# A change to a kernel

A Trainium2 kernel in raw Bass. Each change is traced through the code before it is run; then its result is given, and at the end why.

## The inputs

From the reference program:

~~~python
kernel_name = 'mk_xattn_seq_d4_seqx_r4_62b66b'
~~~

The reference program's inputs, by name, type and shape:

~~~text
x: float32 [4, 512, 256]
ctx_768: float32 [4, 64, 192]
L0_xattn_pre_w1: float32 [192, 256]
L0_xattn_pre_w2: float32 [256, 256]
L0_xattn_norm_w: float32 [4, 256]
L0_xattn_in_proj_w: float32 [4, 1024, 256]
L0_xattn_conv_w: float32 [4, 512, 4]
L0_xattn_conv_b: float32 [4, 512]
L0_xattn_x_proj_w: float32 [4, 48, 512]
L0_xattn_dt_proj_w: float32 [4, 512, 16]
L0_xattn_dt_proj_b: float32 [4, 512]
L0_xattn_A_log: float32 [4, 512, 16]
L0_xattn_D_param: float32 [4, 512]
L0_xattn_out_proj_w: float32 [4, 256, 512]
L0_xattn_final_norm_w: float32 [256]
L1_xattn_ln1_w: float32 [256]
L1_xattn_ln1_b: float32 [256]
L1_xattn_ln2_w: float32 [256]
L1_xattn_ln2_b: float32 [256]
L1_xattn_ln3_w: float32 [256]
L1_xattn_ln3_b: float32 [256]
L1_xattn_sa_qw: float32 [256, 256]
L1_xattn_sa_qb: float32 [256]
L1_xattn_sa_kw: float32 [256, 256]
L1_xattn_sa_kb: float32 [256]
L1_xattn_sa_vw: float32 [256, 256]
L1_xattn_sa_vb: float32 [256]
L1_xattn_sa_pw: float32 [256, 256]
L1_xattn_sa_pb: float32 [256]
L1_xattn_ca_qw: float32 [256, 256]
L1_xattn_ca_qb: float32 [256]
L1_xattn_ca_kw: float32 [256, 192]
L1_xattn_ca_kb: float32 [256]
L1_xattn_ca_vw: float32 [256, 192]
L1_xattn_ca_vb: float32 [256]
L1_xattn_ca_pw: float32 [256, 256]
L1_xattn_ca_pb: float32 [256]
L1_xattn_fc1_w: float32 [1024, 256]
L1_xattn_fc1_b: float32 [1024]
L1_xattn_fc2_w: float32 [256, 1024]
L1_xattn_fc2_b: float32 [256]
L2_xattn_wq1: float32 [256, 1024]
L2_xattn_wk1: float32 [256, 1024]
L2_xattn_wv1: float32 [256, 1024]
L2_xattn_wo1: float32 [1024, 256]
L2_xattn_g1: float32 [256]
L2_xattn_b1: float32 [256]
L2_xattn_wq2: float32 [256, 1024]
L2_xattn_wk2: float32 [192, 1024]
L2_xattn_wv2: float32 [192, 1024]
L2_xattn_wo2: float32 [1024, 256]
L2_xattn_g2: float32 [256]
L2_xattn_b2: float32 [256]
L2_xattn_w_ff: float32 [256, 2048]
L2_xattn_b_ff: float32 [2048]
L2_xattn_w_out: float32 [1024, 256]
L2_xattn_b_out: float32 [256]
L2_xattn_g3: float32 [256]
L2_xattn_b3: float32 [256]
L3_xattn_ln1_g: float32 [256]
L3_xattn_ln1_b: float32 [256]
L3_xattn_ln2_g: float32 [256]
L3_xattn_ln2_b: float32 [256]
L3_xattn_ln3_g: float32 [256]
L3_xattn_ln3_b: float32 [256]
L3_xattn_sa_wq: float32 [256, 1024]
L3_xattn_sa_wk: float32 [256, 1024]
L3_xattn_sa_wv: float32 [256, 1024]
L3_xattn_sa_wo: float32 [1024, 256]
L3_xattn_sa_bo: float32 [256]
L3_xattn_ca_wq: float32 [256, 1024]
L3_xattn_ca_wk: float32 [192, 1024]
L3_xattn_ca_wv: float32 [192, 1024]
L3_xattn_ca_wo: float32 [1024, 256]
L3_xattn_ca_bo: float32 [256]
L3_xattn_ff_w1: float32 [256, 2048]
L3_xattn_ff_b1: float32 [2048]
L3_xattn_ff_w2: float32 [1024, 256]
L3_xattn_ff_b2: float32 [256]
~~~

## The kernel

This version passes the check below. Parts that the changes do not touch are left out, as marked.

~~~python
import numpy as np
import concourse.bass as bass
from concourse import mybir
from contextlib import ExitStack
F32 = mybir.dt.float32
ALU = mybir.AluOpType
ACT = mybir.ActivationFunctionType
AX = mybir.AxisListType
P = 128
D = 256
KD = D // P
NB = 4
CTX = 192
EPS = 1e-5
START = 1
NPRE = 64
S0 = 512
T = NPRE + S0
# ... lines 19 to 22 left out
KI = DI // P
DS = 16
# ... lines 25 to 28 left out
SHRINK = 1.0 / (1.0 + EDGE)
# ... lines 30 to 36 left out
A_CB = A_CONV + KI * DC
A_DTB = A_CB + KI
# ... lines 39 to 47 left out
NDA = 4
# ... lines 49 to 65 left out
N_PREP = len(PREP_AT)
N_END = len(END_AT)
# ... lines 68 to 71 left out
def mamba_stack(nc, hT, IDENT, wa, wb, x_t, ctx_t, pre_w, ones, fin_norm):
    ctx = ExitStack()
    with ctx:
        def sb(name, shape, d=F32):
            return ctx.enter_context(nc.sbuf_tensor(name, shape, d))
# ... lines 77 to 79 left out
        def step(name):
            steps.append(sem(name))
            return steps[-1]
        WA = sb("WA", [P, A_COLS])
        WB = sb("WB", [P, B_COLS])
        ONES = sb("ONES", [P, P])
        FIN = sb("FIN", [P, KD])
        EPSC = sb("EPSC", [P, 1])
        SHRC = sb("SHRC", [P, 1])
        HN = sb("HN", [P, KD, T])
# ... lines 90 to 97 left out
        NEGA = sb("NEGA", [P, 2 * KI * DS])
# ... lines 99 to 101 left out
        DD = sb("DD", [P, 2, KI, P])
        DV = sb("DV", [P, NL, KI])
        BC = sb("BC", [P, NBB, 2, T])
        bc_rows = nc.dram_tensor("bc_rows", (2, NBC * T), F32, kind="Internal").ap()
        DA = sb("DA", [P, NDA, HC])
# ... lines 107 to 120 left out
        s_sq = step("s_sq")
        s_rstd = step("s_rstd")
        s_hn = step("s_hn")
# ... lines 124 to 145 left out
        s_dv = step("s_dv")
        s_ac = step("s_ac")
# ... lines 148 to 365 left out
                    def squares():
                        if end:
                            act.wait_ge(s_tail, START + n - 1)
                        if not scan:
                            act.wait_ge(s_pact, START + 2 * KD)
                            act.wait_ge(s_h, 64)
                        act.activation(HN[:, :, :], hT[:, :, bass.ds(hb, T)], ACT.Square).then_inc(s_sq, 1)
# ... lines 373 to 516 left out
                    def norm():
                        dve.wait_ge(s_rstd, START + nxt + 1)
                        dve.wait_ge(s_wa, 16 * nxt + 16)
                        for k in range(KD):
                            ins = dve.scalar_tensor_tensor(out=HN[:, k, :], in0=hT[:, k, bass.ds(hb, T)],
                                                           scalar=WA[:, A_NORM + k:A_NORM + k + 1],
                                                           in1=RSTD[:, :], op0=ALU.mult, op1=ALU.mult)
                        ins.then_inc(s_hn, 1)
# ... lines 525 to 586 left out
NT = 3
NH = 16
SC = 64
HD = 64
FF = 1024
KF = FF // P
QT = S0 // P
HP = NH // 2
NP = HP
NITS = NB * NP
NN = NITS * QT
HPT = (4, 2, 2)
GATED = (False, True, True)
# ... lines 600 to 605 stand in the diff
V_LNB = V_LNG + 3 * KD
V_BQ = V_LNB + 3 * KD
V_BK = V_BQ + 2 * NP
V_BV = V_BK + 2 * NP
V_BO = V_BV + 2 * NP
V_BF = V_BO + 2 * KD
V_BE = V_BF + 2 * KF
V_SCALE = V_BE + KD
# ... lines 614 to 619 stand in the diff
        tt, first, last = it // PPT[l], it % PPT[l] == 0, it % PPT[l] == PPT[l] - 1
        if last and tt + 1 < ALLT[l]:
# ... lines 622 to 627 stand in the diff
PJ = {}
for _l in range(NT):
    for _u in pj_uses(_l):
        PJ[(_l,) + _u] = len(PJ)
def transformer_layers(nc, hT, IDENT, vecs, whp, wo_d, wff_d, ctx_t, ones, out):
    ctx = ExitStack()
    with ctx:
        def sb(name, shape, d=F32):
            return ctx.enter_context(nc.sbuf_tensor(name, shape, d))
# ... lines 637 to 639 left out
        def step(name):
            steps.append(sem(name))
            return steps[-1]
        ONES = sb("ONES2", [P, P])
        EPSC = sb("EPSC2", [P, 1])
        VEC = sb("VEC", [P, 2, V_COLS])
        CTXD = sb("CTXD", [P, KD, NB, 2, SC])
# ... lines 647 to 653 stand in the diff
        VT = VP[:, 0:4096].rearrange("p (g r c) -> p g r c", g=2, r=QT)
        PT = VP[:, 4096:8192].rearrange("p (h t j q) -> p h t j q", h=2, t=QT, j=2)
# ... lines 656 to 665 left out
        GG = QK[:, 1024:2048].rearrange("p (n k) -> p n k", n=2)
        NMX = sb("NMX", [P, 4, 2])
# ... lines 668 to 676 stand in the diff
        def w_tile(l, x, t, k):
            if HPT[l] == 2:
                return W[:, t, k, x, :]
            return W[:, t * PPT[l], k, x, :]
# ... lines 681 to 699 left out
        s_w = sem("t_w")
        s_wo = [sem("t_wo0"), sem("t_wo1")]
# ... lines 702 to 707 stand in the diff
        s_rstd = step("t_rstd")
        s_hn = step("t_normed")
        s_pj = step("t_projected")
        s_pjf = step("t_projection_taken")
# ... lines 712 to 716 left out
        s_p = step("t_exps")
# ... lines 718 to 722 left out
        s_at = step("t_att")
# ... lines 724 to 737 left out
        s_ca = step("c_att")
# ... lines 739 to 744 left out
        s_dv = step("t_vector_steps")
        s_ac = step("t_scalar_steps")
# ... lines 747 to 758 stand in the diff
                for s in steps:
                    sp.sem_inc(s, START)
        with nc.Block() as block:
            @block.sync
            def _(sp):
                def load_w(l, c):
                    if c:
                        sp.wait_ge(s_pj, START + PJ[l, "k", ALLT[l] - 1] + 1)
                        sp.wait_ge(s_pj, START + PJ[l, "v", ALLT[l] - 1] + 1)
                    elif l:
                        sp.wait_ge(s_cs, START + SBASE[l])
                        sp.wait_ge(s_cq, START + TBASE[l])
                    i = (2 * l + c) * NP
                    sp.dma_start(W[:, :, :, :, :].rearrange("p n k x m -> p n (k x m)"),
                                 whp[i:i + NP, :, :].rearrange("n p c -> p n c")).then_inc(s_w, 16)
                def load_vec(l):
# ... lines 775 to 779 left out
                    for h in range(HPT[l]):
                        of = vecs[l, h % 2 * HD:h % 2 * HD + HW[l], V_BQ + h // 2:V_BO]
# ... lines 782 to 819 left out
                sp.dma_start(out[:, 1, :, :], xv[:, 1, :, :]).then_inc(s_out, 16)
                sp.wait_ge(s_out, 32)
            @block.gpsimd
            def _(pool):
                pool.memset(EPSC[:, :], EPS).then_inc(s_zero, 1)
# ... lines 825 to 855 stand in the diff
                        pe.wait_ge(s_pjf, START + PJ[l, kind, i])
                    def project(kind, tt):
                        b, t = tt // NTL[l], tt % NTL[l]
                        take(kind, tt)
                        pe.wait_ge(s_hn, START + 3 * l * NB + b + 1)
# ... lines 861 to 864 left out
                    def value_rows(pc):
                        b, g, r = pc // NTL[l], pc % NTL[l] // QT, pc % QT
                        take("v", pc)
                        pe.wait_ge(s_hn, START + 3 * l * NB + b + 1)
                        for k in range(KD):
                            mm = pe.matmul(as_rows(l, PS[:, B_J, :]), HN[:, k, b * S0 + r * P:b * S0 + (r + 1) * P], w_rows(l, g, k),
                                           start=(k == 0), stop=(k == KD - 1))
                        mm.then_inc(s_pj, 1)
# ... lines 873 to 883 left out
                    def turn(n):
                        ng = l * NN + n
                        for j in range(2):
                            pe.wait_ge(s_ps, START + 2 * ng + j + 1)
                            pe.wait_ge(s_pt, START + 2 * ng + j - 1 if ng else START)
                            for kt in range(QT):
                                mm = pe.transpose(PS[:, B_T + j, kt * P:(kt + 1) * P], PR[:, n % 3, j, kt * P:(kt + 1) * P],
                                                  IDENT[:, :])
                            mm.then_inc(s_tp, 1)
                    def values(it, half):
                        hh = 2 * it + half
                        tt, t = it // PPT[l], it // PPT[l] % NTL[l]
                        pe.wait_ge(s_pt, START + 2 * (l * NN + 2 * hh + 2))
                        pe.wait_ge(s_vn, START + TBASE[l] + tt // QT * QT + QT)
                        pe.wait_ge(s_at, START + TBASE[l] + tt)
                        for kt in range(QT):
                            for j in range(2):
                                r = row(l, it % NP, j)
                                c = t % QT * P + r
                                mm = pe.matmul(PS[r:r + HW[l], B_V, half * 256:(half + 1) * 256],
                                               VT[:, tt // QT % 2, kt, c:c + HW[l]], PT[:, hh % 2, kt, j, :],
                                               start=(kt == 0), stop=(kt == QT - 1), skip_group_check=True)
                        mm.then_inc(s_pv, 1)
                    def finish(b, m):
                        take("o", b * KD + m)
# ... lines 909 to 918 stand in the diff
                        value_rows(r)
                    project("q", 0)
# ... lines 921 to 923 left out
                    for it in range(NITS):
                        tt = it // PPT[l]
                        first, last = it % PPT[l] == 0, it % PPT[l] == PPT[l] - 1
                        for i in range(QT):
# ... lines 928 to 930 left out
                            if n + 2 < NN:
                                scores(n + 2)
                            if n:
# ... lines 934 to 953 stand in the diff
                        if i < NTL[l]:
                            for k, r in ((0, P), (1, CTX_C - P)):
                                mm = pe.matmul(PS[:, setup_bank(i), 0:NB * SC].rearrange("p (b s) -> p b s", b=NB),
# ... lines 957 to 963 left out
                def cross_attention(l):
                    wo = wo_of(l, 1)
# ... lines 966 to 981 left out
                    def turn(it):
                        e = l * NITS + it
                        pe.wait_ge(s_cp, START + e + 1)
                        pe.wait_ge(s_ctr, START + (e - 1 if it >= 2 else l * NITS))
                        for qt in range(QT):
                            mm = pe.transpose(PS[:, 4 + it % 2, qt * P:(qt + 1) * P], PB[:, it % 2, qt * P:(qt + 1) * P], IDENT[:, :])
                        mm.then_inc(s_ct, 1)
                    def values(it):
                        e, tt = l * NITS + it, it // PPT[l]
                        pe.wait_ge(s_ctr, START + e + 1)
                        if it % PPT[l] == 0:
                            pe.wait_ge(s_ca, START + TBASE[l] + (tt - 1 if tt >= 2 else 0))
                        pe.matmul(PS[:, 6 + tt % 2, :], VB[:, it // NP, it % NP, :], PTC[:, it % 2, :],
                                  start=(it % PPT[l] == 0), stop=(it % PPT[l] == PPT[l] - 1)).then_inc(s_co, 1)
# ... lines 996 to 1029 stand in the diff
                            for g in range(2) if GATED[l] else (0,):
                                c = (g * FF if GATED[l] else 0) + f * P
                                for k in range(KD):
                                    mm = pe.matmul(PS[:, 2 * (f % 2) + g, :], w1[:, k, c:c + P],
                                                   HN[:, k, b * S0:(b + 1) * S0], start=(k == 0), stop=(k == KD - 1))
                            mm.then_inc(s_fa, 1)
                        def second(f):
# ... lines 1037 to 1042 stand in the diff
                            mm.then_inc(s_fo if f == KF - 1 else s_f2, 1)
                        first(0)
                        for f in range(KF):
# ... lines 1046 to 1077 stand in the diff
                        act.wait_ge(s_pj, START + PJ[l, "k", tt] + 1)
                        act.wait_ge(s_sc, START + l * NN + max(tt - 1, 0) * PPT[l] * QT)
                        c = V_BK + t * PPT[l]
                        act.activation(K[:, tt % 2, :], PS[:, B_J, :], ACT.Identity, bias=VEC[:, l % 2, c:c + 1]).then_inc(s_k, 1)
                        act.wait_ge(s_k, START + TBASE[l] + tt + 1)
                        act.sem_inc(s_pjf, 1)
                    def value_rows(pc):
                        vg, r = pc // QT, pc % QT
                        act.wait_ge(s_pj, START + PJ[l, "v", pc] + 1)
                        act.wait_ge(s_pv, START + l * 2 * NITS + max(vg - 1, 0) * QT * PPT[l] * 2)
                        act.activation(VT[:, vg % 2, r, :], PS[:, B_J, :], ACT.Copy).then_inc(s_vn, 1)
                        act.wait_ge(s_vn, START + TBASE[l] + pc + 1)
                        act.sem_inc(s_pjf, 1)
                    def exps(n):
                        ng = l * NN + n
                        act.wait_ge(s_mx, START + ng + 1)
                        act.wait_ge(s_tp, START + 2 * (ng - 2) if n >= 3 else START)
                        for j in range(2):
                            act.activation(PR[:, n % 3, j, :], PS[:, B_S + 2 * (n % 2) + j, :], ACT.Exp,
                                           bias=NMX[:, n % 4, j:j + 1], accum_out=SUM[:, n % 4, j:j + 1]).then_inc(s_p, 1)
# ... lines 1098 to 1102 left out
                    for it in range(NITS):
                        tt = it // PPT[l]
                        first, last = it % PPT[l] == 0, it % PPT[l] == PPT[l] - 1
                        for i in range(QT):
                            n = it * QT + i
                            if last and tt + 1 < ALLT[l] and i == 1:
# ... lines 1109 to 1116 stand in the diff
                        act.wait_ge(s_cs, START + SBASE[l] + i + 1)
                        src = PS[:, setup_bank(i), :]
                        if i < NTL[l]:
                            for h in range(HPT[l]):
                                r, p, j = slice(h * HW[l], (h + 1) * HW[l]), i * PPT[l] + h // 2, h % 2
                                c = V_BK + NP + i * PPT[l]
                                ins = act.activation(KB[r, p, :, j * SC:(j + 1) * SC],
                                                     src[r, 0:NB * SC].rearrange("p (b s) -> p b s", b=NB), ACT.Identity,
                                                     bias=VEC[r, l % 2, c:c + 1])
                        else:
                            g, b = (i - NTL[l]) // NB, (i - NTL[l]) % NB
                            for j in range(2):
                                r = slice(j * SC, (j + 1) * SC)
                                for q in range(PPT[l]):
# ... lines 1131 to 1133 left out
                                    ins = act.activation(to[:, g * QT:(g + 1) * QT, q, h * HW[l]:(h + 1) * HW[l]], of, ACT.Copy)
                        ins.then_inc(s_cse, 1)
                def cross_attention(l):
# ... lines 1137 to 1139 left out
                    def turned(it):
                        e = l * NITS + it
                        act.wait_ge(s_ct, START + e + 1)
                        act.wait_ge(s_co, START + (e - 1 if it >= 2 else l * NITS))
                        act.activation(PTC[:, it % 2, :], PS[:, 4 + it % 2, :], ACT.Copy).then_inc(s_ctr, 1)
                    def output(it):
# ... lines 1146 to 1167 stand in the diff
                                act.wait_ge(s_fm, START + (it * KF + f - 1 if f >= 2 else it * KF))
                                act.activation(GE[:, f % 2, :], PS[:, 2 * (f % 2) + 1, :], ACT.Gelu,
                                               bias=VEC[:, l % 2, c:c + 1]).then_inc(s_fg, 1)
                            else:
                                act.wait_ge(s_f2, START + (it * (KF - 1) + f - 1 if f >= 2 else it * (KF - 1)))
                                if f < 2:
# ... lines 1174 to 1190 stand in the diff
            def _(dve):
                dve.wait_ge(s_zero, START + 1)
                def pack(l, c):
                    dve.wait_ge(s_w, 16 * (2 * l + c + 1))
                    w6 = W[:, :, :, :, :].rearrange("p (t q) k x m -> p t q k x m", q=2)
                    for i, (q, of, to) in enumerate(((0, 64, 32), (1, 0, 64), (1, 64, 96))):
                        if i:
# ... lines 1198 to 1227 stand in the diff
                        dve.wait_ge(s_pj, START + PJ[l, "q", tt] + 1)
                        dve.wait_ge(s_sc, START + l * NN + max(tt - 1, 0) * PPT[l] * QT)
                        dve.tensor_scalar(Q[:, tt % 2, :], PS[:, B_J, :], VEC[:, l % 2, c:c + 1],
                                          VEC[:, l % 2, V_SCALE:V_SCALE + 1], ALU.add, ALU.mult).then_inc(s_q, 1)
                        dve.wait_ge(s_q, START + TBASE[l] + tt + 1)
                        dve.sem_inc(s_pjf, 1)
# ... lines 1234 to 1242 left out
                    def copies(n):
                        ng = l * NN + n
                        hh, i = n // 2, n % 2
                        for j in range(2):
                            dve.wait_ge(s_tp, START + 2 * ng + j + 1)
                            if i == 0 and j == 0:
                                dve.wait_ge(s_pv, START + l * 2 * NITS + max(hh - 1, 0))
                            dve.tensor_copy(PT[:, hh % 2, :, j, i * P:(i + 1) * P],
                                            PS[:, B_T + j, :].rearrange("p (t q) -> p t q", t=QT)).then_inc(s_pt, 1)
                    def output(tt):
# ... lines 1253 to 1259 stand in the diff
                        dve.scalar_tensor_tensor(out=xv[:, m, b, :], in0=PS[:, B_J, :], scalar=VEC[:, l % 2, c:c + 1],
                                                 in1=xv[:, m, b, :], op0=ALU.add, op1=ALU.add).then_inc(s_x, 1)
                        dve.wait_ge(s_x, START + l * XADD + b * KD + m + 1)
                        dve.sem_inc(s_pjf, 1)
                    query(0)
                    shift(0)
                    shift(1)
                    for it in range(NITS):
                        tt = it // PPT[l]
                        last = it % PPT[l] == PPT[l] - 1
                        for i in range(QT):
# ... lines 1271 to 1276 left out
                            if n + 2 < NN:
                                shift(n + 2)
                            if n:
# ... lines 1280 to 1285 stand in the diff
                        add(NB - 1, m)
                def cross_attention(l):
                    def query(tt):
                        t = tt % NTL[l]
                        dve.wait_ge(s_cq, START + TBASE[l] + tt + 1)
# ... lines 1291 to 1306 left out
                    def normalise(it):
# ... lines 1308 to 1314 left out
                        dve.tensor_tensor(split(PB[:, it % 2, :]), split(PB[:, it % 2, :]),
                                          r.unsqueeze(2).broadcast_to([P, 8, SC]), ALU.mult).then_inc(s_cp, 1)
                    def add(b, m):
                        c = V_BO + KD + m
# ... lines 1319 to 1339 stand in the diff
                                dve.wait_ge(s_fo, START + it)
                            c = V_BF + f
                            dve.scalar_tensor_tensor(out=GG[:, f % 2, :], in0=PS[:, 2 * (f % 2), :],
                                                     scalar=VEC[:, l % 2, c:c + 1], in1=GE[:, f % 2, :],
                                                     op0=ALU.add, op1=ALU.mult).then_inc(s_fm, 1)
                        dve.wait_ge(s_fo, START + it + 1)
                        for m in range(KD):
                            c = V_BE + m
                            dve.scalar_tensor_tensor(out=xv[:, m, b, :], in0=PS[:, 4 + 2 * (b % 2) + m, :],
# ... lines 1349 to 1367 stand in the diff
    with ctx:
        hT = ctx.enter_context(nc.sbuf_tensor("stream", [P, KD, NB * T], F32))
        IDENT = ctx.enter_context(nc.sbuf_tensor("ident_sb", [P, P], F32))
# ... lines 1371 to 1409 left out
        scale=(D // NH) ** -0.5))
# ... lines 1411 to 1415 left out
        scale=HD ** -0.5))
# ... lines 1417 to 1422 left out
    vecs, whp, wo, wff = [], [], [], []
    for a in layers:
        cols = a["gains"] + a["shifts"] + [a["qkv_b"][c][x] for x in range(3) for c in range(2)] + a["o_b"] + [a["b1"], a["b2"]]
        vecs.append(np.concatenate([_chunks(c) for c in cols] + [np.full((P, 1), a["scale"], np.float32)], axis=1))
# ... lines 1427 to 1438 left out
    vecs, whp, wo, wff = _layer_arrays(kw)
# ... lines 1440 to 1456 left out
~~~

## The check

Each version is built for the chip and then run in the instruction-level simulator with its race detector on. The run must end, and the outputs must be finite and agree with the reference within bounds. A version can fail by a data race, a semaphore race, a deadlock, NaN or inf, wrong values, a read of memory that it has not written, or a refusal by the build. The simulator fills memory that was never written with NaN and refuses most reads of bytes that still belong to an earlier tile.

## Change 1, to the kernel above

~~~diff
--- before.py
+++ after.py
@@ -600,6 +600,7 @@
 HW = tuple(P // h for h in HPT)
 NTL = tuple(NH // h for h in HPT)
 PPT = tuple(h // 2 for h in HPT)
+NAT = 12
 ALLT = tuple(NB * t for t in NTL)
 TBASE = tuple(sum(ALLT[:l]) for l in range(NT + 1))
 V_LNG = 0
@@ -614,6 +615,22 @@
 V_COLS = V_SCALE + 1
 O_COLS = NTL[1] * D
 F_COLS = KD * 2 * FF + KF * D
+def job(l, w, b):
+    return (3 * l + w) * NB + b
+def self_norms(l):
+    at = {1: job(0, 0, 2), 4: job(0, 0, 3)} if l == 0 else {3: job(l, 0, NB - 1)}
+    at.update({NP * (b + 1) + 3: job(l, 1, b) for b in range(NB - 1)})
+    return at
+def cross_norms(l):
+    at = {2: job(l, 1, NB - 1)}
+    at.update({NP * (b + 1) + 7: job(l, 2, b) for b in range(NB - 1)})
+    return at
+def ff_norm(l, b):
+    if b == 0:
+        return job(l, 2, NB - 1)
+    return job(l + 1, 0, b - 1) if l + 1 < NT else None
+LN_AT = [self_norms(l) for l in range(NT)]
+CN_AT = [cross_norms(l) for l in range(NT)]
 def pj_uses(l):
     uses = [("v", r) for r in range(QT)] + [("q", 0), ("k", 0)]
     for it in range(NITS):
@@ -622,6 +639,9 @@
             uses += [("q", tt + 1), ("k", tt + 1)]
         if it >= NP and 1 <= it % NP <= KD:
             uses.append(("o", (it // NP - 1) * KD + it % NP - 1))
+        for q, kind in ((0, "mean"), (1, "var")):
+            if it - q in LN_AT[l]:
+                uses.append((kind, LN_AT[l][it - q]))
         if first and tt + QT < ALLT[l]:
             uses.append(("v", tt + QT))
     return uses + [("o", (NB - 1) * KD + m) for m in range(KD)]
@@ -647,7 +667,7 @@
         W = sb("W", [P, NP, KD, 3, P])
         WO = sb("WO", [P, 2, O_COLS])
         HN = sb("HN2", [P, KD, NB * S0])
-        ATT = sb("ATT", [P, 2, NTL[1], S0])
+        ATT = sb("ATT", [P, NAT, S0])
         KB = sb("KB", [P, NP, NB, P])
         VB = sb("VB", [P, NB, NP, P])
         VP = sb("VP", [P, 8192])
@@ -668,9 +688,8 @@
         SUM = sb("SUM", [P, 4, 2])
         INV = sb("INV", [P, 4, 2])
         CST = sb("CST", [P, 2, 3, 8])
-        attf = ATT[:, :, :, :].rearrange("p a t s -> p (a t s)")
-        LSQ = attf[:, 0:NB * KD * S0].rearrange("p (b k n) -> p b k n", b=NB, k=KD)
-        LRS = attf[:, NB * KD * S0:NB * (KD + 1) * S0].rearrange("p (b n) -> p b n", b=NB)
+        LSQ = sb("LSQ", [P, 2, KD, S0])
+        LRS = sb("LRS", [P, 2, S0])
         PS = ctx.enter_context(nc.psum_tensor("PS", [P, 8, 512], F32))
         B_S, B_T, B_V, B_J = 0, 4, 6, 7
         xv = hT[:, :, :].rearrange("p k (b t) -> p k b t", t=T)[:, :, :, NPRE:T]
@@ -702,6 +721,8 @@
         s_wp = step("t_w_packed")
         s_x = step("t_x")
         s_mean = step("t_mean")
+        s_pre = step("t_halves_added")
+        s_sqs = step("t_squares_added")
         s_cent = step("t_centred")
         s_sq = step("t_squares")
         s_var = step("t_var")
@@ -747,12 +768,17 @@
         s_out = sem("t_out_stored")
         XADD = 3 * NB * KD
         VECS = (16 * 7, 16 * 7, 16 * 8)
+        def stream_at(g):
+            l, w, b = g // (3 * NB), g // NB % 3, g % NB
+            if w == 0:
+                return START + max(l * XADD - (NB - 1 - b) * KD, 0) if l else START
+            return START + l * XADD + (w - 1) * NB * KD + (b + 1) * KD
         def row(l, p, j):
             return ((p % PPT[l]) * 2 + j) * HW[l]
         SETUPS = tuple(NTL[l] + NB * (NH * HW[l] // 512) for l in range(NT))
         SBASE = tuple(sum(SETUPS[:l]) for l in range(NT + 1))
         def setup_bank(i):
-            return 4 + i % 4
+            return i % 4
         with nc.Block() as block:
             @block.sync
             def _(sp):
@@ -825,31 +851,40 @@
                 def zero_blocks():
                     pool.memset(KB[:, :, :, :], 0.0).then_inc(s_kbz, 1)
                     pool.memset(VB[:, :, :, :], 0.0).then_inc(s_kbz, 1)
+                def halves_added(g):
+                    pool.wait_ge(s_x, stream_at(g))
+                    b = g % NB
+                    pool.tensor_tensor(LSQ[:, g % 2, 0, :], xv[:, 0, b, :], xv[:, 1, b, :], ALU.add).then_inc(s_pre, 1)
+                def squares_added(g):
+                    pool.wait_ge(s_sq, START + g + 1)
+                    pool.tensor_tensor(LSQ[:, g % 2, 0, :], LSQ[:, g % 2, 0, :], LSQ[:, g % 2, 1, :], ALU.add).then_inc(s_sqs, 1)
+                zero_blocks()
                 for l in range(NT):
-                    if l < 2:
-                        pool.wait_ge(s_ca, START + TBASE[l])
-                        zero_blocks()
                     for n in range(NN):
                         ng = l * NN + n
                         pool.wait_ge(s_r, START + ng + 1)
                         for j in range(2):
                             pool.tensor_scalar(PR[:, n % 3, j, :], PR[:, n % 3, j, :], INV[:, n % 4, j:j + 1], None,
                                                ALU.mult).then_inc(s_ps, 1)
+                    for at in sorted(CN_AT[l]):
+                        halves_added(CN_AT[l][at])
+                        squares_added(CN_AT[l][at])
+                    if l == 0:
+                        pool.wait_ge(s_ca, START + TBASE[1])
+                        zero_blocks()
+                    for b in range(NB):
+                        if ff_norm(l, b) is not None:
+                            halves_added(ff_norm(l, b))
+                            squares_added(ff_norm(l, b))
             @block.tensor
             def _(pe):
                 pe.wait_ge(s_const, 48)
-                def means(l, w, bank):
-                    for b in range(NB):
-                        pe.wait_ge(s_x, START + (l * XADD + ((w - 1) * NB * KD + KD * (b + 1) if w else 0)))
-                        for k in range(KD):
-                            mm = pe.matmul(PS[:, bank + b, :], ONES[:, :], xv[:, k, b, :], start=(k == 0), stop=(k == KD - 1))
-                        mm.then_inc(s_mean, 1)
-                def variances(l, w, bank):
-                    for b in range(NB):
-                        pe.wait_ge(s_sq, START + (3 * l + w) * NB + b + 1)
-                        for k in range(KD):
-                            mm = pe.matmul(PS[:, bank + b, :], ONES[:, :], LSQ[:, b, k, :], start=(k == 0), stop=(k == KD - 1))
-                        mm.then_inc(s_var, 1)
+                def mean(g, bank):
+                    pe.wait_ge(s_pre, START + g + 1)
+                    pe.matmul(PS[:, bank, :], ONES[:, :], LSQ[:, g % 2, 0, :], start=True, stop=True).then_inc(s_mean, 1)
+                def variance(g, bank):
+                    pe.wait_ge(s_sqs, START + g + 1)
+                    pe.matmul(PS[:, bank, :], ONES[:, :], LSQ[:, g % 2, 0, :], start=True, stop=True).then_inc(s_var, 1)
                 def self_attention(l):
                     wo = wo_of(l, 0)
                     def take(kind, i):
@@ -909,10 +944,11 @@
                         pe.wait_ge(s_at, START + TBASE[l] + (b + 1) * NTL[l])
                         pe.wait_ge(s_wo[0], 64 * (l + 1))
                         for t in range(NTL[l]):
-                            mm = pe.matmul(PS[:, B_J, :], wo[:, t, m * P:(m + 1) * P], ATT[:, b % 2, t, :],
+                            mm = pe.matmul(PS[:, B_J, :], wo[:, t, m * P:(m + 1) * P], ATT[:, (b * NTL[l] + t) % NAT, :],
                                            start=(t == 0), stop=(t == NTL[l] - 1))
                         mm.then_inc(s_pj, 1)
-                    pe.wait_ge(s_rstd, START + (3 * l + 1) * NB)
+                    pe.wait_ge(s_x, START + l * XADD)
+                    pe.wait_ge(s_rstd, START + job(l, 0, NB - 1 if l else 2))
                     pe.wait_ge(s_w, 16 * (2 * l + 1))
                     pe.wait_ge(s_wp, START + 6)
                     for r in range(QT):
@@ -934,20 +970,31 @@
                                 turn(n - 1)
                             if i == 1 and it:
                                 values(it - 1, 1)
+                            if i == 2 and it >= NP and 1 <= it % NP <= KD:
+                                finish(it // NP - 1, it % NP - 1)
+                            if i == 2 and it in LN_AT[l]:
+                                take("mean", LN_AT[l][it])
+                                mean(LN_AT[l][it], B_J)
+                            if i == 2 and it - 1 in LN_AT[l]:
+                                take("var", LN_AT[l][it - 1])
+                                variance(LN_AT[l][it - 1], B_J)
+                            if i == 3 and first and tt + QT < ALLT[l]:
+                                value_rows(tt + QT)
                             if i == 3:
                                 values(it, 0)
-                            if i == 2 and it >= NP and 1 <= it % NP <= KD:
-                                finish(it // NP - 1, it % NP - 1)
-                            if i == 3 and first and tt + QT < ALLT[l]:
-                                value_rows(tt + QT)
+                    cross_setup(l, 0, 4)
                     turn(NN - 1)
+                    cross_setup(l, 4, 6)
                     values(NITS - 1, 1)
+                    cross_setup(l, 6, SETUPS[l])
                     for m in range(KD):
                         finish(NB - 1, m)
-                def cross_setup(l):
+                def cross_setup(l, of, to):
                     pe.wait_ge(s_w, 16 * (2 * l + 2))
                     pe.wait_ge(s_wp, START + 12)
-                    for i in range(SETUPS[l]):
+                    if of == 0:
+                        pe.wait_ge(s_p, START + 2 * (l + 1) * NN)
+                    for i in range(of, to):
                         sg = SBASE[l] + i
                         if i >= 4:
                             pe.wait_ge(s_cse, START + sg - 3)
@@ -996,34 +1043,41 @@
                     def finish(b, m):
                         i = b * KD + m
                         pe.wait_ge(s_x, START + l * XADD + NB * KD + i)
+                        pe.wait_ge(s_rstd, START + job(l, 1, NB - 1) + b + 1)
                         pe.wait_ge(s_ca, START + TBASE[l] + (b + 1) * NTL[l])
                         pe.wait_ge(s_wo[1], 64 * (l + 1))
                         for t in range(NTL[l]):
-                            mm = pe.matmul(PS[:, 1, :], wo[:, t, m * P:(m + 1) * P], ATT[:, b % 2, t, :],
+                            mm = pe.matmul(PS[:, 1, :], wo[:, t, m * P:(m + 1) * P], ATT[:, (b * NTL[l] + t) % NAT, :],
                                            start=(t == 0), stop=(t == NTL[l] - 1))
                         mm.then_inc(s_op, 1)
-                    pe.wait_ge(s_rstd, START + (3 * l + 2) * NB)
                     pe.wait_ge(s_cse, START + SBASE[l + 1])
-                    for at in range(NITS + 3):
+                    for at in range(NITS + 4):
                         if at < NITS and at % PPT[l] == 0:
                             query(at // PPT[l])
-                        if 0 <= at - 3:
-                            values(at - 3)
-                        if 0 <= at - 2 < NITS:
-                            turn(at - 2)
+                        if 0 <= at - 3 < NITS:
+                            turn(at - 3)
                         if 0 <= at - 1 < NITS:
                             scores(at - 1)
-                        if NP + 3 <= at < NITS and at % NP in (3, 4):
-                            finish(at // NP - 1, at % NP - 3)
+                        if 0 <= at - 4:
+                            values(at - 4)
+                        if NP + 4 <= at < NITS and at % NP in (4, 5):
+                            finish(at // NP - 1, at % NP - 4)
+                        if at in CN_AT[l]:
+                            mean(CN_AT[l][at], 1)
+                        if at - 2 in CN_AT[l]:
+                            pe.wait_ge(s_cent, START + CN_AT[l][at - 2] + 1)
+                            variance(CN_AT[l][at - 2], 1)
                     for m in range(KD):
                         finish(NB - 1, m)
                 def feed_forward(l):
                     w1, w2 = ff_of(l)
                     pe.wait_ge(s_wff, 32 * l + 32)
-                    pe.wait_ge(s_rstd, START + (3 * l + 3) * NB)
                     for b in range(NB):
                         it = l * NB + b
+                        g = ff_norm(l, b)
                         def first(f):
+                            if f == 0 and b == 0:
+                                pe.wait_ge(s_x, START + l * XADD + 2 * NB * KD)
                             if f == 0:
                                 pe.wait_ge(s_hn, START + (3 * l + 2) * NB + b + 1)
                             pe.wait_ge(s_fm, START + (it * KF + f - 1 if it * KF + f else 0))
@@ -1037,6 +1091,8 @@
                             pe.wait_ge(s_fm, START + it * KF + f + 1)
                             if f == 0:
                                 pe.wait_ge(s_x, START + l * XADD + 2 * NB * KD + max(b - 1, 0) * KD)
+                                if b and ff_norm(l, b - 1) is not None:
+                                    pe.wait_ge(s_rstd, START + ff_norm(l, b - 1) + 1)
                             for m in range(KD):
                                 mm = pe.matmul(PS[:, 4 + 2 * (b % 2) + m, :], w2[:, f, m * P:(m + 1) * P], GG[:, f % 2, :],
                                                start=(f == 0), stop=(f == KF - 1))
@@ -1046,32 +1102,30 @@
                             if f + 1 < KF:
                                 first(f + 1)
                             second(f)
+                            if f == 1 and g is not None:
+                                mean(g, 4 + 2 * ((b + 1) % 2))
+                            if f == 4 and g is not None:
+                                variance(g, 5 + 2 * ((b + 1) % 2))
+                for b in range(2):
+                    mean(job(0, 0, b), b)
+                for b in range(2):
+                    variance(job(0, 0, b), 2 + b)
                 for l in range(NT):
-                    means(l, 0, 0)
-                    variances(l, 0, 0)
                     self_attention(l)
-                    means(l, 1, 0)
-                    cross_setup(l)
-                    variances(l, 1, 0)
                     cross_attention(l)
-                    means(l, 2, 4)
-                    variances(l, 2, 4)
                     feed_forward(l)
             @block.scalar
             def _(act):
                 act.wait_ge(s_zero, START + 1)
-                def squares(l, w):
-                    n = (3 * l + w) * NB
-                    for b in range(NB):
-                        act.wait_ge(s_cent, START + n + b + 1)
-                        act.activation(LSQ[:, b, :, :], HN[:, :, b * S0:(b + 1) * S0], ACT.Square).then_inc(s_sq, 1)
-                def deviations(l, w, bank):
-                    n = (3 * l + w) * NB
-                    for b in range(NB):
-                        act.wait_ge(s_var, START + n + b + 1)
-                        act.activation(LRS[:, b, :], PS[:, bank + b, :], ACT.Ln, bias=EPSC[:, 0:1]).then_inc(s_ac, 1)
-                        act.wait_ge(s_ac, START + n + b + 1)
-                        act.activation(LRS[:, b, :], LRS[:, b, :], ACT.Exp, scale=-0.5).then_inc(s_rstd, 1)
+                def squares(g):
+                    b = g % NB
+                    act.wait_ge(s_cent, START + g + 1)
+                    act.activation(LSQ[:, g % 2, :, :], HN[:, :, b * S0:(b + 1) * S0], ACT.Square).then_inc(s_sq, 1)
+                def deviation(g, bank):
+                    act.wait_ge(s_var, START + g + 1)
+                    act.activation(LRS[:, g % 2, :], PS[:, bank, :], ACT.Ln, bias=EPSC[:, 0:1]).then_inc(s_ac, 1)
+                    act.wait_ge(s_ac, START + g + 1)
+                    act.activation(LRS[:, g % 2, :], LRS[:, g % 2, :], ACT.Exp, scale=-0.5).then_inc(s_rstd, 1)
                 def self_attention(l):
                     def key(tt):
                         t = tt % NTL[l]
@@ -1109,8 +1163,14 @@
                                 key(tt + 1)
                             if n + 2 < NN:
                                 exps(n + 2)
+                            if i == 0 and it - 1 in LN_AT[l]:
+                                squares(LN_AT[l][it - 1])
+                            if i == 2 and it - 1 in LN_AT[l]:
+                                deviation(LN_AT[l][it - 1], B_J)
+                                act.sem_inc(s_pjf, 1)
                             if i == 3 and first and tt + QT < ALLT[l]:
                                 value_rows(tt + QT)
+                    cross_setup(l)
                 def cross_setup(l):
                     act.wait_ge(s_kbz, START + 2 * min(l + 1, 2))
                     for i in range(SETUPS[l]):
@@ -1146,22 +1206,33 @@
                         tt = it // PPT[l]
                         b, t = tt // NTL[l], tt % NTL[l]
                         act.wait_ge(s_co, START + l * NITS + it + 1)
-                        if b >= 2 and t == 0:
-                            act.wait_ge(s_x, START + l * XADD + NB * KD + (b - 1) * KD)
+                        if tt >= NAT:
+                            act.wait_ge(s_x, START + l * XADD + NB * KD + ((tt - NAT) // NTL[l] + 1) * KD)
                         c = V_BV + NP + t * PPT[l]
-                        act.activation(ATT[:, b % 2, t, :], PS[:, 6 + tt % 2, :], ACT.Identity,
+                        act.activation(ATT[:, tt % NAT, :], PS[:, 6 + tt % 2, :], ACT.Identity,
                                        bias=VEC[:, l % 2, c:c + 1]).then_inc(s_ca, 1)
-                    for at in range(NITS + 3):
-                        if at >= 3 and (at - 3) % PPT[l] == PPT[l] - 1:
-                            output(at - 3)
-                        if 0 <= at - 2 < NITS:
-                            turned(at - 2)
+                    for at in range(NITS + 4):
+                        if 0 <= at - 3 < NITS:
+                            turned(at - 3)
+                        if at >= 4 and (at - 4) % PPT[l] == PPT[l] - 1:
+                            output(at - 4)
                         if 0 <= at - 1 < NITS:
                             exps(at - 1)
+                        if at - 1 in CN_AT[l]:
+                            squares(CN_AT[l][at - 1])
+                        if at - 2 in CN_AT[l]:
+                            deviation(CN_AT[l][at - 2], 1)
                 def feed_forward(l):
                     for b in range(NB):
                         it = l * NB + b
+                        g = ff_norm(l, b)
                         for f in range(KF):
+                            if f == 3 and g is not None:
+                                squares(g)
+                            if f == 6 and g is not None:
+                                act.preload_act_table_set("natural_log_exp_and_others")
+                                deviation(g, 5 + 2 * ((b + 1) % 2))
+                                act.preload_act_table_set("gelu_and_others")
                             act.wait_ge(s_fa, START + it * KF + f + 1)
                             c = V_BF + KF + f
                             if GATED[l]:
@@ -1174,17 +1245,16 @@
                                     act.wait_ge(s_fo, START + it)
                                 act.activation(GG[:, f % 2, :], PS[:, 2 * (f % 2), :], ACT.Gelu,
                                                bias=VEC[:, l % 2, c:c + 1]).then_inc(s_fm, 1)
+                act.preload_act_table_set("natural_log_exp_and_others")
+                for b in range(2):
+                    squares(job(0, 0, b))
+                for b in range(2):
+                    deviation(job(0, 0, b), 2 + b)
                 for l in range(NT):
-                    act.preload_act_table_set("natural_log_exp_and_others")
-                    squares(l, 0)
-                    deviations(l, 0, 0)
+                    if l:
+                        act.preload_act_table_set("natural_log_exp_and_others")
                     self_attention(l)
-                    squares(l, 1)
-                    cross_setup(l)
-                    deviations(l, 1, 0)
                     cross_attention(l)
-                    squares(l, 2)
-                    deviations(l, 2, 4)
                     act.preload_act_table_set("gelu_and_others")
                     feed_forward(l)
             @block.vector
@@ -1198,30 +1268,34 @@
                             dve.wait_ge(s_wp, START + 6 * c + 2 * i)
                         for x in range(2):
                             dve.tensor_copy(w6[:, :, 0, :, x, to:to + HW[l]], w6[:, :, q, :, x, of:of + HW[l]]).then_inc(s_wp, 1)
-                def centre(l, w, bank):
-                    n = (3 * l + w) * NB
+                def halves_added(g):
+                    dve.wait_ge(s_x, stream_at(g))
+                    b = g % NB
+                    dve.tensor_tensor(LSQ[:, g % 2, 0, :], xv[:, 0, b, :], xv[:, 1, b, :], ALU.add).then_inc(s_pre, 1)
+                def centre(g, bank):
+                    b = g % NB
+                    dve.wait_ge(s_mean, START + g + 1)
+                    dve.tensor_tensor(HN[:, :, b * S0:(b + 1) * S0], xv[:, :, b, :],
+                                      PS[:, bank, :].unsqueeze(1).broadcast_to([P, KD, S0]), ALU.subtract).then_inc(s_cent, 1)
+                def squares_added(g):
+                    dve.wait_ge(s_sq, START + g + 1)
+                    dve.tensor_tensor(LSQ[:, g % 2, 0, :], LSQ[:, g % 2, 0, :], LSQ[:, g % 2, 1, :], ALU.add).then_inc(s_sqs, 1)
+                def norm(g):
+                    l, w, b = g // (3 * NB), g // NB % 3, g % NB
                     if w == 0:
                         dve.wait_ge(s_vec, VECS[l])
-                    for b in range(NB):
-                        dve.wait_ge(s_mean, START + n + b + 1)
-                        for k in range(KD):
-                            ins = dve.tensor_tensor(HN[:, k, b * S0:(b + 1) * S0], xv[:, k, b, :], PS[:, bank + b, :], ALU.subtract)
-                        ins.then_inc(s_cent, 1)
-                def norm(l, w):
-                    n = (3 * l + w) * NB
-                    for b in range(NB):
-                        dve.wait_ge(s_rstd, START + n + b + 1)
-                        for k in range(KD):
-                            v = HN[:, k, b * S0:(b + 1) * S0]
-                            c = V_LNG + w * KD + k
-                            dve.scalar_tensor_tensor(out=v, in0=v, scalar=VEC[:, l % 2, c:c + 1], in1=LRS[:, b, :],
-                                                     op0=ALU.mult, op1=ALU.mult).then_inc(s_dv, 1)
-                        for k in range(KD):
-                            v = HN[:, k, b * S0:(b + 1) * S0]
-                            c = V_LNB + w * KD + k
-                            dve.wait_ge(s_dv, START + (n + b) * KD + k + 1)
-                            ins = dve.tensor_scalar(v, v, VEC[:, l % 2, c:c + 1], None, ALU.add)
-                        ins.then_inc(s_hn, 1)
+                    dve.wait_ge(s_rstd, START + g + 1)
+                    for k in range(KD):
+                        v = HN[:, k, b * S0:(b + 1) * S0]
+                        c = V_LNG + w * KD + k
+                        dve.scalar_tensor_tensor(out=v, in0=v, scalar=VEC[:, l % 2, c:c + 1], in1=LRS[:, g % 2, :],
+                                                 op0=ALU.mult, op1=ALU.mult).then_inc(s_dv, 1)
+                    for k in range(KD):
+                        v = HN[:, k, b * S0:(b + 1) * S0]
+                        c = V_LNB + w * KD + k
+                        dve.wait_ge(s_dv, START + g * KD + k + 1)
+                        ins = dve.tensor_scalar(v, v, VEC[:, l % 2, c:c + 1], None, ALU.add)
+                    ins.then_inc(s_hn, 1)
                 def self_attention(l):
                     def query(tt):
                         c = V_BQ + tt % NTL[l] * PPT[l]
@@ -1253,7 +1327,7 @@
                         b, t = tt // NTL[l], tt % NTL[l]
                         c = V_BV + t * PPT[l]
                         dve.wait_ge(s_pv, START + l * 2 * NITS + 2 * (tt + 1) * PPT[l])
-                        dve.tensor_scalar(ATT[:, b % 2, t, :], PS[:, B_V, :], VEC[:, l % 2, c:c + 1], None, ALU.add).then_inc(s_at, 1)
+                        dve.tensor_scalar(ATT[:, tt % NAT, :], PS[:, B_V, :], VEC[:, l % 2, c:c + 1], None, ALU.add).then_inc(s_at, 1)
                     def add(b, m):
                         c = V_BO + m
                         dve.wait_ge(s_pj, START + PJ[l, "o", b * KD + m] + 1)
@@ -1280,6 +1354,18 @@
                                 copies(n - 1)
                             if i == 2 and it and (it - 1) % PPT[l] == PPT[l] - 1:
                                 output((it - 1) // PPT[l])
+                            if i == 0 and it in LN_AT[l]:
+                                halves_added(LN_AT[l][it])
+                            if i == 2 and it in LN_AT[l]:
+                                centre(LN_AT[l][it], B_J)
+                                dve.wait_ge(s_cent, START + LN_AT[l][it] + 1)
+                                dve.sem_inc(s_pjf, 1)
+                            if i == 0 and it - 1 in LN_AT[l]:
+                                squares_added(LN_AT[l][it - 1])
+                            if i == 0 and it - 2 in LN_AT[l]:
+                                norm(LN_AT[l][it - 2])
+                    if HPT[l] == 4:
+                        pack(l, 1)
                     copies(NN - 1)
                     output(ALLT[l] - 1)
                     for m in range(KD):
@@ -1319,21 +1405,32 @@
                         dve.wait_ge(s_op, START + l * NB * KD + b * KD + m + 1)
                         dve.scalar_tensor_tensor(out=xv[:, m, b, :], in0=PS[:, 1, :], scalar=VEC[:, l % 2, c:c + 1],
                                                  in1=xv[:, m, b, :], op0=ALU.add, op1=ALU.add).then_inc(s_x, 1)
-                    for at in range(NITS + 2):
-                        if at >= 2:
+                    for at in range(NITS + 4):
+                        if 0 <= at - 2 < NITS:
                             normalise(at - 2)
                         if at < NITS and at % PPT[l] == 0:
                             query(at // PPT[l])
                         if 0 <= at - 1 < NITS:
                             shift(at - 1)
-                        if NP + 4 <= at < NITS and at % NP in (4, 5):
-                            add(at // NP - 1, at % NP - 4)
+                        if NP + 5 <= at < NITS and at % NP in (5, 6):
+                            add(at // NP - 1, at % NP - 5)
+                        if at - 1 in CN_AT[l]:
+                            centre(CN_AT[l][at - 1], 1)
+                        if at - 3 in CN_AT[l]:
+                            norm(CN_AT[l][at - 3])
                     for m in range(KD):
                         add(NB - 1, m)
                 def feed_forward(l):
                     for b in range(NB):
                         it = l * NB + b
-                        for f in range(KF) if GATED[l] else ():
+                        g = ff_norm(l, b)
+                        for f in range(KF):
+                            if f == 3 and g is not None:
+                                centre(g, 4 + 2 * ((b + 1) % 2))
+                            if f == KF - 1 and g is not None:
+                                norm(g)
+                            if not GATED[l]:
+                                continue
                             dve.wait_ge(s_fg, START + GBASE[l] + b * KF + f + 1)
                             dve.wait_ge(s_f2, START + (it * (KF - 1) + f - 1 if f >= 2 else it * (KF - 1)))
                             if f < 2:
@@ -1349,19 +1446,18 @@
                                                      scalar=VEC[:, l % 2, c:c + 1], in1=xv[:, m, b, :],
                                                      op0=ALU.add, op1=ALU.add).then_inc(s_x, 1)
                 GBASE = (0, 0, NB * KF)
+                for b in range(2):
+                    halves_added(job(0, 0, b))
+                for b in range(2):
+                    centre(job(0, 0, b), b)
+                for b in range(2):
+                    squares_added(job(0, 0, b))
+                for b in range(2):
+                    norm(job(0, 0, b))
+                pack(0, 0)
                 for l in range(NT):
-                    if HPT[l] == 4:
-                        pack(l, 0)
-                    centre(l, 0, 0)
-                    norm(l, 0)
                     self_attention(l)
-                    if HPT[l] == 4:
-                        pack(l, 1)
-                    centre(l, 1, 0)
-                    norm(l, 1)
                     cross_attention(l)
-                    centre(l, 2, 4)
-                    norm(l, 2)
                     feed_forward(l)
 def build(nc, a, out):
     ctx = ExitStack()
~~~

### Trace

**1. Hunks in order.**
- NAT=12.
- Tables job, self_norms, cross_norms, ff_norm.
- PJ gains "mean" and "var".
- ATT becomes 12 slots.
- LSQ and LRS become own tensors of two slots by g%2.
- New s_pre, s_sqs and stream_at; setup_bank moves from 4..7 to 0..3.
- Pool: zero_blocks moved; halves and squares added for the CN and ff jobs.
- PE: mean/variance per job; cross_setup split 0-4, 4-6, rest; cross loop skewed by one; ff norms in the idle pair of banks 4..7.
- ACT: squares/deviation per job, cross_setup moved, table preloads.
- DVE: centre, norm, halves and squares per job; pack moved.

**2. Numbers.** HPT (4,2,2) gives NTL (4,8,8), PPT (2,1,1), ALLT (16,32,32), TBASE (0,16,48), SETUPS (8,16,16); XADD=24. Job order g is 3l·4+w·4+b. Jobs 0,1 run up front, 2,3 in self layer 0 at it=1,4; job(l,1,0..2) at it=11,19,27; job(l,1,3) at cross at=2; job(l,2,0..2) at 15,23,31; job(l,2,3) at ff b=0; job(l+1,0,0..2) at ff b=1..3; job(l+1,0,3) at it=3 of the next self. Each g occurs once, in increasing order, so thresholds START+g+1 match.

**3. Two engines increment s_pre and s_sqs; can a wrong increment meet a wait?** DVE does job(l,1,2) at it=27; Pool's job(l,1,3) waits `stream_at` = START+24l+8, raised by DVE's last self add, later on DVE. In reverse, DVE's halves at it=3 follow its norm of job(l+1,0,2), which depends on Pool's sums. Ordered both ways.

**4. LSQ/LRS reuse.** Is LSQ[g%2] free when Pool writes it with only an s_x wait? For job(l,2,1) the wait is add(1,1) at DVE at=22; norm of g-2=job(l,1,3) ran at at=5 behind s_rstd, hence behind variance's read. For job(l+1,0,1), s_x covers the ff b=1 adds, after norm(job(l,2,3)) at b=0, f=7. squares(g) overwrites half 0 after s_cent, which follows s_mean. LRS is written after s_var(g), downstream of centre(g), which DVE issues after norm(g-2). Free in each case.

**5. Bank 7 sharing in self.** PE order within an it: q and k, then `finish` at i=2, mean, var, then value_rows at i=3; PJ lists q,k,o,mean,var,v. The q/k project lines are left out. "o" falls at it%8 in {1,2}, mean at 3, var at 4, so none share an it (layer 0: its 1,2,4,5 are below NP). The mean is released by DVE after `wait_ge(s_cent, ...)`; the var by ACT's sem_inc, after the s_ac wait that proves the Ln read of PSUM finished. take() serialises the rest.

**6. Does the self schedule cycle?** Key 11: DVE halves at i=0, PE mean at i=2, DVE centre at i=2; it=12: ACT squares at i=0 after exps(n+2), DVE squares_added at i=0 after shift(n+2), PE variance and ACT deviation at i=2; it=13: norm. Each wait points to the same or an earlier n with its producer issued first. value_rows now precedes values(it,0): at tt=4, layer 1, ACT needs s_pv 8 past the layer base, i.e. values(3,1), issued at it=4, i=1. No cycle.

**7. HN overwritten too early?** centre(job(l,1,b)) runs at it=8(b+1)+3. Batch b's last q,k and v projections are issued before it=8(b+1), ahead of the mean on PE; the Trainium skill's TensorE page says MATMULs start and complete in program order. Cross queries of batch b end before at=8(b+1), and centre(job(l,2,b)) is at 8(b+1)+8. In ff, batch b-1 is centred during b, after its first() matmuls.

**8. ATT with 12 slots.** Self, layer 1: output(12) at it=13 replaces tt 0, read by finish(0) at it=9,10; output(20) at 21 replaces tt 8, read at 17,18; output(28) at 29 replaces tt 16, read at 25,26. Each s_pv comes from a later PE matmul. Cross: output(12) waits for 1 batch of adds, output(20) for 2, output(28) for 3; those adds sit at DVE at=14, 22, 30, the outputs at 16, 24, 32. Layer 0's output(12) is at at=29, waiting for the at=14 add. Neither race nor deadlock.

**9. Cross skew.** exps(it) reuses PB[it%2] at at=it+1, while turn(it-2) is now also at PE it+1. ACT's turned(it-2) precedes exps(it) and waits s_ct, so that read is over. PTC: turned(it) waits s_co through it-2. turn needs normalise of it at DVE at=it+2, one trip earlier. finish(b,0) at 8(b+1)+4 needs output of it 8b+7, at ACT 8(b+1)+3. The last norm key 31 ends at at=34, inside NITS+4.

**10. Bank 1 in cross.** At at=2, setup's readers are covered by s_cse. Mean at 15 follows s_pre, hence add(0,1). Variance at 17 waits s_cent. finish(1) at 20 waits s_rstd through job(l,2,0); finish(3) through job(l,2,2). Bank 7's last self add is covered by the at=2 mean, before values at tt=1.

**11. Early cross_setup.** Banks 0-3 still hold scores? `wait_ge(s_p, START + 2 * (l + 1) * NN)` means all exps are done. turn and values use 4-6, finish 7. PE needs s_wp START+12: DVE's pack(0,1) stands before copies(NN-1), and load_w(l,1) waits only for projections. ACT waits s_kbz: START+2 at l=0, START+4 after; Pool's second zeroing waits for all layer-0 cross outputs. Waits SP makes before load_w are left out.

**12. Feed forward.** b=0 mean uses bank 6, var 7; b=1 uses 4,5. s_pre implies the b-1 adds have left that pair; b=0 waits for every cross add. second(0) of the next b waits s_rstd, after Ln's read. Trip: mean ends PE f=1, centre DVE f=3, squares ACT f=3, variance PE f=4, deviation ACT f=6, norm DVE f=7. second(4) needs ACT f=4, after squares; no loop back. Both table sets are preloaded around deviation. norm(job(2,0,·)) waits VECS[2] during layer 1's ff; the SP lines issuing that load are left out.

**13. Removed waits.** The `s_rstd` (3l+1)·NB wait is replaced by s_x START+24l plus job(l,0,3), or 2 at l=0, which frees banks 0-3 of the opening jobs. Projections wait s_hn: batch 3 is ready at it=6 (layer 0) or 5, well before use.

**14. Legality and space.** Pool's adds touch SBUF only; centre has one PSUM input, a broadcast bank. ATT shrinks 8192 bytes, LSQ and LRS add 12288: +4096 net. The total cannot be formed because tensors are left out.

**15. Weighing.** No printed line yields a failure. The riskiest new access is exps writing PB in the trip of turn(it-2), closed by turned() standing first on ACT. Unseen SP load order and the space total remain as doubt. The forecast is a pass.

Verdict before the run: it passes the check (chance of passing: 77 in 100).

### Result

The version deadlocked.

~~~text
DeadlockException: Deadlock detected!
simulate(): machine quiescent with 17 timeline(s) still parked — deadlock:
  core 0 I-14867: parked on SemWait { wait: SyncWait { sync_type: semaphore, id: 159, ant_name: Some("t_projected"), wait_mode: sem_ge_imm, wait_value: Some(65), wait_reg: None }, receive_overhead_ns: 0 }
  core 0 I-14947: parked on SemWait { wait: SyncWait { sync_type: semaphore, id: 167, ant_name: Some("t_inverse"), wait_mode: sem_ge_imm, wait_value: Some(15), wait_reg: None }, receive_overhead_ns: 35 }
  core 0 I-16465: parked on SemWait { wait: SyncWait { sync_type: semaphore, id: 160, ant_name: Some("t_projection_taken"), wait_mode: sem_ge_imm, wait_value: Some(13), wait_reg: None }, receive_overhead_ns: 12 }
[cut]
~~~

## Trying a fix

`t_projection_taken` 13 is the tensor engine's `take("q", 2)`: `PJ` is 12, so uses 0 to 11 must be released. Layer 0's uses are v0-v3, q0, k0, v4, q1, k1, mean, var, v5. `take` at v5 passed, so only v5's release is missing. ACT's `value_rows(5)` waits for `s_pj` at 13, but the change's `mean` and `variance` raise only `s_mean` and `s_var`. Ten matmul uses leave `s_pj` at 11. `t_projected` 65 is SP's `load_w(0, 1)` on k15, `PJ` 63; `t_inverse` 15 is likely Pool at n=13; both starve behind this. Each norm use must also count in `s_pj`. Adding it in the self loop keeps `PJ` common to both counters. Cross and feed-forward calls have no `PJ` entry and need none.

~~~diff
--- before.py
+++ after.py
@@ -976,7 +976,11 @@
                                 take("mean", LN_AT[l][it])
                                 mean(LN_AT[l][it], B_J)
+                                pe.wait_ge(s_mean, START + LN_AT[l][it] + 1)
+                                pe.sem_inc(s_pj, 1)
                             if i == 2 and it - 1 in LN_AT[l]:
                                 take("var", LN_AT[l][it - 1])
                                 variance(LN_AT[l][it - 1], B_J)
+                                pe.wait_ge(s_var, START + LN_AT[l][it - 1] + 1)
+                                pe.sem_inc(s_pj, 1)
                             if i == 3 and first and tt + QT < ALLT[l]:
                                 value_rows(tt + QT)
~~~

Every `PJ` entry now raises `s_pj` once, so v5 reaches 13 and later waits agree. Each added wait needs only the matmul just issued, so it closes no cycle. The increment follows `take`, hence the previous use's count and its reader's wait, so no semaphore race is expected. No memory is added. Schedules past layer 0's third iteration have not yet run, and a second fault there, in left-out lines or a race, is the main risk. Chance of passing: 77 in 100.

The patched version passed the check.

The pass confirms that the norm uses were missing from `s_pj`; no chip run was made. The patch cures the fault and keeps the whole change. Its waits on `s_mean` and `s_var` hold the tensor engine more than the count needs, and no run tested the increments without them. Recounted thresholds at the `s_pj` waits would also do. That `project` raises `s_pj` and that Pool waits for `t_inverse` rest on left-out lines.

## Why change 1 failed

The rule comes from the code: a threshold must count that semaphore's own increments. In the kernel before the change every use in `PJ` was a projection that raised `s_pj` and was then released through `s_pjf`, so one table served both semaphores. A chip would hang too; the Trainium skill's page on debugging hangs names unsatisfiable semaphore waits as a cause.

The trace in hindsight. Step 5 is where the cause was missed. It listed `PJ` order with mean and var in it, checked only the `s_pjf` releases, and ended "take() serialises the rest". It assumed that the waits on `s_pj` still matched, though the same table feeds them and both new matmuls raise other semaphores. Counting the increments of `s_pj` up to v5 would have shown the shortfall. Only the increment in `project` stands in lines left out, and the waits of the kernel before the change imply it.

Step 2's statement that thresholds match covers only the job counters indexed by g. Step 6's "Each wait points to the same or an earlier n with its producer issued first" and "No cycle" are false. It checked issue order and the `s_pv` wait but not the `s_pj` wait in the same `value_rows`: the next increment of `s_pj` stood behind `take("q", 2)`, which itself waited for ACT to release v5. Step 11 accepted that `load_w(l,1)` "waits only for projections" without recounting its threshold. Step 15's "No printed line yields a failure" falls with these.

To carry over. When a change adds entries to an index table that several semaphores' thresholds share, list for each semaphore which entries increment it, and recount every wait whose threshold comes from an index after the first new entry.
